# A change to a kernel

A Trainium2 kernel in raw Bass. Each change is traced through the code before it is run; then its result is given, and at the end why.

## The inputs

From the reference program:

~~~python
kernel_name = 'mk_seq_postln_d1_jaxref_r8_5fa99a'
_drawn_inputs = setup_inputs
def setup_inputs(seed: int=0):
    np.random.seed(seed)
    _w = jnp.asarray
    def _L0_attn_setup():
        import jax, jax.numpy as jnp
        import numpy as np
        from jax import lax
        D_MODEL, D_STATE, D_CONV, EXPAND = (128, 16, 4, 2)
        D_INNER = EXPAND * D_MODEL
        B, L = (2, 256)
        key = jax.random.key(seed)
        ks = jax.random.split(key, 8)
        s_in = 1.0 / np.sqrt(D_MODEL)
        s_xp = 1.0 / np.sqrt(D_INNER)
        x = jax.random.normal(ks[0], (B, L, D_MODEL), dtype=jnp.float32)
        W_in = jax.random.uniform(ks[1], (2 * D_INNER, D_MODEL), minval=-s_in, maxval=s_in)
        conv_w = jax.random.uniform(ks[2], (D_INNER, 1, D_CONV), minval=-0.5, maxval=0.5)
        conv_b = jax.random.uniform(ks[3], (D_INNER,), minval=-0.5, maxval=0.5)
        W_xproj = jax.random.uniform(ks[4], (1 + 2 * D_STATE, D_INNER), minval=-s_xp, maxval=s_xp)
        W_dt = jax.random.uniform(ks[5], (D_INNER, 1), minval=-1.0, maxval=1.0)
        b_dt = jax.random.uniform(ks[6], (D_INNER,), minval=-1.0, maxval=1.0)
        A_log = jnp.log(jnp.broadcast_to(jnp.arange(1, D_STATE + 1, dtype=jnp.float32), (D_INNER, D_STATE)))
        D = jnp.ones((D_INNER,), dtype=jnp.float32)
        W_out = jax.random.uniform(ks[7], (D_MODEL, D_INNER), minval=-s_xp, maxval=s_xp)
        return {'x': x, 'W_in': W_in, 'conv_w': conv_w, 'conv_b': conv_b, 'W_xproj': W_xproj, 'W_dt': W_dt, 'b_dt': b_dt, 'A_log': A_log, 'D': D, 'W_out': W_out}
    _L0_attn_in = _L0_attn_setup()
    def _L0_ffn_setup():
        import jax, jax.numpy as jnp
        import numpy as np
        D_MODEL = 128
        HIDDEN = 512
        N_EXPERTS = 8
        TOP_K = 2
        key = jax.random.key(seed)
        k_x, k_r, k_w1, k_w2 = jax.random.split(key, 4)
        x = jax.random.normal(k_x, (2, 128, D_MODEL), dtype=jnp.float32)
        Wr = jax.random.normal(k_r, (D_MODEL, N_EXPERTS), dtype=jnp.float32) * 0.02
        W1 = jax.random.normal(k_w1, (N_EXPERTS, D_MODEL, HIDDEN), dtype=jnp.float32) * 0.02
        W2 = jax.random.normal(k_w2, (N_EXPERTS, HIDDEN, D_MODEL), dtype=jnp.float32) * 0.02
        return {'x': x, 'Wr': Wr, 'W1': W1, 'W2': W2}
    _L0_ffn_in = _L0_ffn_setup()
    _d = {'L0_attn_x': _L0_attn_in['x'], 'L0_attn_W_in': _L0_attn_in['W_in'], 'L0_attn_conv_w': _L0_attn_in['conv_w'], 'L0_attn_conv_b': _L0_attn_in['conv_b'], 'L0_attn_W_xproj': _L0_attn_in['W_xproj'], 'L0_attn_W_dt': _L0_attn_in['W_dt'], 'L0_attn_b_dt': _L0_attn_in['b_dt'], 'L0_attn_A_log': _L0_attn_in['A_log'], 'L0_attn_D': _L0_attn_in['D'], 'L0_attn_W_out': _L0_attn_in['W_out'], 'L0_ffn_Wr': _L0_ffn_in['Wr'], 'L0_ffn_W1': _L0_ffn_in['W1'], 'L0_ffn_W2': _L0_ffn_in['W2']}
    _x0 = _d['L0_attn_x']
    _d['L0_attn_x'] = jax.random.normal(jax.random.fold_in(jax.random.key(seed), 1), (8, 512, 128), dtype=_x0.dtype)
    del _x0
    return _d
def setup_inputs(seed=0):
    import zlib
    import numpy as np
    out = dict(_drawn_inputs(seed))
    spreads = {'L0_attn_D': (1.0, 0.6)}
    factors = {'L0_attn_W_xproj': 8.0, 'L0_attn_W_dt': 8.0, 'L0_attn_b_dt': 8.0, 'L0_attn_A_log': 8.0}
    for name, (base, spread) in spreads.items():
        noise = np.random.default_rng([zlib.crc32(name.encode()), seed]).standard_normal(out[name].shape)
        drawn = base * np.exp(spread * noise) if base else spread * noise
        out[name] = jnp.asarray(drawn.astype(out[name].dtype))
    for name, factor in factors.items():
        out[name] = (out[name] * factor).astype(out[name].dtype)
    return out
~~~

## The kernel

This version passes the check below. Parts that the changes do not touch are left out, as marked.

~~~python
import concourse.bass as bass
from concourse import mybir
from contextlib import ExitStack
F32 = mybir.dt.float32
BF16 = mybir.dt.bfloat16
ALU = mybir.AluOpType
ACT = mybir.ActivationFunctionType
P = 128
B, L, DM = 8, 512, 128
DI, NS, KC = 256, 16, 4
NH = DI // P
TT = L // P
NT = B * TT
EPS = 1e-5
NE, HID = 8, 512
HC = HID // P
RING = 8
NSL = -(-(NT + NE - 1) // RING) * RING
STAGE = 4
XW = DM + 2
NTOK = NT * P
GT = 4
NG = NT // GT
LOG_PQ = [(1.0093576036046876, 1.1060657414085027), (-0.08225355201896584, 3.257478545131043),
          (-1.42473938465796, 2.7021118179052617), (-2.321691391327299, 0.43240818485899907)]
LOG_C = 0.005232626352594947
class Batch:
    def __init__(self, pair, base):
        self.pair, self.base = pair, base
        self.n = 2 * pair + base
        self.turn = pair + base // 2
        self.par = base % 2
        self.first = isinstance(pair, int) and self.n == 0
    def step(self, d):
        return Batch(self.pair, self.base + d)
    def unit(self, s):
        return self.n * NS + s
class Tile:
    def __init__(self, ring, base):
        self.n = RING * ring + base
        self.const = isinstance(self.n, int)
        self.k, self.turn = base % RING, ring + base // RING
        self.s = base % STAGE
        self.sturn = RING // STAGE * ring + base // STAGE
def wait(eng, sem, value):
    if isinstance(value, int) and value <= 0:
        return
    eng.wait_ge(sem, value)
def build(nc, x, xT, winN, winzT, conv_w, conv_b, wxT, w_dt, b_dt, a_log, d_skip, woutT, wr, w1, w2, out):
    ctx = ExitStack()
    with ctx:
        def sb(name, shape, dt=F32):
            return ctx.enter_context(nc.sbuf_tensor(name, shape, dt))
        def pb(name, shape, dt=F32):
            return ctx.enter_context(nc.psum_tensor(name, shape, dt))
        def sem(name):
            return ctx.enter_context(nc.semaphore(name))
        win_nat = sb("win_nat", [P, NH, DM])
        winz = sb("winz", [P, DI])
# ... lines 60 to 65 left out
        A = sb("A", [P, NH, NS])
# ... lines 67 to 70 left out
        wconv = sb("wconv", [P, NH, KC, P])
        wbc = sb("wbc", [P, NH, 3, 2 * NS])
        wdtb = sb("wdtb", [P, NH, P])
        pick = sb("pick", [96, 2 * NS, P], BF16)
        rows = sb("rows", [P, 2 * NS])
        logp = sb("logp", [P, len(LOG_PQ)])
        half_neg = sb("half_neg", [P, TT])
        xTb = sb("xTb", [P, 2, KC - 1 + L])
        xtok = sb("xtok", [P, 2, TT, DM])
        cx = sb("cx", [P, NH, L])
        xc = sb("xc", [P, 2, NH, L])
# ... lines 82 to 88 left out
        parts = sb("parts", [96, 2, L], BF16)
# ... lines 90 to 98 left out
        NB4 = 4
        da = sb("da", [P, NB4, NH, L])
        hs = sb("hs", [P, NB4, NH, L])
        hc = sb("hc", [P, NB4, NH, L])
        csb = sb("csb", [P, NB4, L])
        x1 = sb("x1", [P, NT, XW])
        w1_sb = hs[:, :, :, :].rearrange("p b h t -> p (b h t)")
        w2_sb = hc[:, :, :, :].rearrange("p b h t -> p (b h t)")
# ... lines 107 to 110 left out
        xs_sb = room[:, rows_at:turned_at].rearrange("p (i c) -> p i c", c=XW)
        xsT = room[:, turned_at:res_at].rearrange("p (i c) -> p i c", c=P)
        res = room[:, res_at:res_at + STAGE * DM].rearrange("p (i c) -> p i c", c=DM)
        wr_sb = sb("wr_sb", [P, NE])
        zero = sb("zero", [P, XW])
        tri = sb("tri", [P, P], BF16)
        ones = sb("ones", [P, P], BF16)
# ... lines 118 to 146 left out
        toki = sb("toki", [P, NT], mybir.dt.int32)
        ones_f = sb("ones_f", [P, NE])
        trif = sb("trif", [P, P])
        iot = sb("iot", [P, NT, NE], mybir.dt.int32)
        tnoi = sb("tnoi", [1, NSL, NE], mybir.dt.int32)
        xs_d = nc.dram_tensor("sorted_tokens", (NSL * P, XW), F32, kind="Internal").ap()
        BU = [pb(f"BU{i}", [P, NH, L]) for i in range(2)]
        CB = pb("CB", [P, L])
        Y = pb("Y", [P, NH, L])
        PJ = pb("PJ", [P, L])
# ... lines 157 to 161 left out
        s_prep = sem("dve_prep")
# ... lines 163 to 165 left out
        s_xT = [sem(f"xT_in{i}") for i in range(2)]
# ... lines 167 to 177 left out
        s_bc = sem("bc_ready")
        s_hi = sem("bc_high")
        s_rest = sem("bc_rest")
        s_mid = sem("bc_mid")
        s_lo = sem("bc_low")
        s_z = sem("z_ready")
        s_zr = sem("z_copied")
        s_sz = sem("silu_z_ready")
        s_B = sem("B_spread")
        s_C = sem("C_spread")
        s_Cc = sem("C_copied")
        s_a = sem("decay_ready")
        s_ub = sem("ub_ready")
        s_h = sem("h_ready")
        s_hc = sem("hc_ready")
# ... lines 193 to 196 left out
        s_oa = sem("residual_added")
# ... lines 198 to 205 left out
        s_zs = sem("zero_made")
        s_zf = sem("sorted_tokens_cleared")
        s_carry = sem("carry_ones")
        s_iot = sem("index_patterns")
        s_tri = sem("route_constants")
        s_xTp = sem("x1_transposed")
        s_xTc = sem("x1_transpose_copied")
# ... lines 213 to 237 left out
        def sequences(eng, body, last):
            body(Batch(0, 0))
            with eng.Fori(0, (B - 2) // 2) as pair:
                body(Batch(pair, 1))
                body(Batch(pair, 2))
            last(Batch(0, B - 1))
        def sorted_tiles(eng, step):
            for i in range(RING):
                step(lambda d, i=i: Tile(0, i + d))
            with eng.Fori(1, NSL // RING - 1) as ring:
                for i in range(RING):
                    step(lambda d, i=i: Tile(ring, i + d))
            for i in range(RING):
                step(lambda d, i=i: Tile(NSL // RING - 1, i + d))
        @block.sync
        def _(sp):
            for dst, src in ((win_nat[:, :, :], winN), (winz[:, :], winzT), (cw[:, :, :], conv_w),
                             (cb[:, :], conv_b), (wx[:, :, :], wxT), (wdt[:, :], w_dt), (bdt[:, :], b_dt),
                             (alog[:, :, :], a_log), (dsk[:, :], d_skip), (wout[:, :, :], woutT),
                             (wr_sb[:, :], wr)):
                sp.dma_start(dst, src).then_inc(s_w, 16)
            sp.wait_ge(s_zs, 1)
            sp.dma_start(xs_d.rearrange("(j p) c -> p j c", p=P),
                         zero[:, :].unsqueeze(1).to_broadcast([P, NSL, XW])).then_inc(s_zf, 16)
            def load(b):
                wait(sp, s_z, 2 * (b.n - 1))
                sp.dma_start(xTb[:, b.par, KC - 1:], xT[:, bass.ds(b.n, 1), :].rearrange("p a t -> p (a t)")).then_inc(s_xT[b.par], 16)
                wait(sp, s_oa, b.n - 1)
                sp.dma_start(xtok[:, b.par, :, :], x[:, bass.ds(b.n * TT, TT), :]).then_inc(s_xt[b.par], 16)
            load(Batch(0, 0))
            load(Batch(0, 1))
            with sp.Fori(0, (B - 2) // 2) as pair:
                load(Batch(pair, 2))
                load(Batch(pair, 3))
            sp.wait_ge(s_hc, B * NS)
            sp.dma_start(w1_sb.rearrange("p (e h) -> p e h", e=NE), w1).then_inc(s_we, 16)
            sp.wait_ge(s_y, B * NS * NH)
            sp.dma_start(w2_sb.rearrange("p (e k c) -> p e k c", e=NE, k=HC), w2).then_inc(s_we, 16)
            def load_tile(j):
                wait(sp, s_r2, j.n - RING + 1)
                wait(sp, s_num, j.n - RING + 1)
                sp.dma_start(xs_sb[:, j.k, :], xs_d[bass.ds(j.n * P, P), :]).then_inc(s_xs[j.k], 16)
            sp.wait_ge(s_sc, 16 * NT)
            for j in range(RING):
                load_tile(Tile(0, j))
            def step(tile):
                j = tile(RING)
                if not j.const or j.n < NSL:
                    load_tile(j)
            sorted_tiles(sp, step)
        @block.tensor
        def _(pe):
            pe.wait_ge(s_diag, NH * KC)
            pe.wait_ge(s_w, 176)
            for h in range(NH):
                if h:
                    pe.wait_ge(s_wcc, h)
                for k in range(KC):
                    last = nc.tensor.matmul(PJ[:, k * P:(k + 1) * P], win_nat[:, h, :], diagw[:, h, k, :],
                                            start=True, stop=True)
                last.then_inc(s_wcp, 1)
            pe.wait_ge(s_wcc, NH)
            def conv(b, h, taps=range(KC)):
                if 0 in taps:
                    if h == 0:
                        pe.wait_ge(s_xT[b.par], 16 * (b.turn + 1))
                        wait(pe, s_zr, 2 * b.n)
                    else:
                        pe.wait_ge(s_cx, 2 * b.n + 1)
                for k in taps:
                    last = nc.tensor.matmul(PJ[:, :], wconv[:, h, k, :], xTb[:, b.par, k:k + L],
                                            start=(k == 0), stop=(k == KC - 1))
                if KC - 1 in taps:
                    last.then_inc(s_conv, 1)
            def dt(b):
                pe.wait_ge(s_xc, b.n + 1)
                for h in range(NH):
                    last = nc.tensor.matmul(PJ[:, :], wdtb[:, h, :], xc[:, b.par, h, :],
                                            start=(h == 0), stop=(h == NH - 1))
                last.then_inc(s_dt, 1)
            def bc(b):
                pe.wait_ge(s_dtu, 4 * (b.n + 1))
                for h in range(NH):
                    last = nc.tensor.matmul(PJ[0:96, :], wbc[:, h, :, :].rearrange("p a s -> p (a s)"),
                                            xc[:, b.par, h, :], start=(h == 0), stop=(h == NH - 1))
                last.then_inc(s_bc, 1)
            def z(b, h):
                if h == 0:
                    pe.wait_ge(s_rest, b.n + 1)
                    wait(pe, s_oa, b.n - 1)
                else:
                    pe.wait_ge(s_zr, 2 * b.n + 1)
                nc.tensor.matmul(PJ[:, :], winz[:, h * P:(h + 1) * P], xTb[:, b.par, KC - 1:],
                                 start=True, stop=True).then_inc(s_z, 1)
            def out_proj(b, after_rest, tiles=range(TT)):
                if 0 in tiles:
                    pe.wait_ge(s_yg, b.n + 1)
                if after_rest:
                    pe.wait_ge(s_rest, b.n + 3)
                for j in tiles:
                    for h in range(NH):
                        last = nc.tensor.matmul(PJ[:, j * P:(j + 1) * P], yg[:, h, j * P:(j + 1) * P],
                                                wout[:, h, :], start=(h == 0), stop=(h == NH - 1))
                if TT - 1 in tiles:
                    last.then_inc(s_o, 1)
            def spread_b(b, s, h):
                m = NH * b.unit(s) + h
                if s == 0 and h == 0:
                    pe.wait_ge(s_lo, b.n + 1)
                wait(pe, s_h, m - 3)
                nc.tensor.matmul(BU[s % 2][:, h, :], pick[:, s, :], parts[:, b.par, :],
                                 start=True, stop=True).then_inc(s_B, 1)
            def spread_c(b, s):
                n = b.unit(s)
                if s == 0:
                    pe.wait_ge(s_lo, b.n + 1)
                wait(pe, s_Cc, n)
                nc.tensor.matmul(CB[:, :], pick[:, NS + s, :], parts[:, b.par, :],
                                 start=True, stop=True).then_inc(s_C, 1)
            def y_sum(b, s, h):
                n = b.unit(s)
                if s == 0:
                    wait(pe, s_y2, 0 if b.first else 2 * b.n + h - 1)
                pe.wait_ge(s_hc, n + 1)
                nc.tensor.matmul(Y[:, h, :], ident[:, :], hc[:, s % NB4, h, :],
                                 start=(s == 0), stop=(s == NS - 1)).then_inc(s_y, 1)
            pe.wait_ge(s_pick, 1)
            pe.wait_ge(s_prep, 3)
            first = Batch(0, 0)
            conv(first, 0)
            conv(first, 1)
            dt(first)
            bc(first)
            z(first, 0)
            z(first, 1)
            spread_c(first, 0)
            spread_c(first, 1)
            YLAG = 4
            def half_slot(b, s, h, more):
                spread_b(b, s, h)
                if h == 0:
                    if s + 2 < NS:
                        spread_c(b, s + 2)
                    elif more:
                        spread_c(b.step(1), s + 2 - NS)
                if s >= YLAG:
                    y_sum(b, s - YLAG, h)
                elif not b.first:
                    y_sum(b.step(-1), s - YLAG + NS, h)
            def body(b):
                nb = b.step(1)
                for s in range(NS):
                    for h in range(NH):
                        half_slot(b, s, h, True)
                        if s in (0, 1):
                            conv(nb, 0, [2 * s + h])
                        if s in (3, 4):
                            conv(nb, 1, [2 * (s - 3) + h])
                        if s == 6 and h == 1:
                            dt(nb)
                        if s == 8 and h == 1:
                            bc(nb)
                        if s in (11, 12) and not b.first:
                            out_proj(b.step(-1), s == 11 and h == 0, [2 * (s - 11) + h])
                        if s == 13 and h == 1:
                            z(nb, 0)
                        if s == 15 and h == 1:
                            z(nb, 1)
            def last_body(b):
                for s in range(NS):
                    for h in range(NH):
                        half_slot(b, s, h, False)
                        if s in (6, 7):
                            if s == 6 and h == 0:
                                pe.wait_ge(s_zr, 2 * B)
                            out_proj(b.step(-1), False, [2 * (s - 6) + h])
                for s in range(NS - YLAG, NS):
                    for h in range(NH):
                        y_sum(b, s, h)
                pe.wait_ge(s_Cc, B * NS)
                pe.wait_ge(s_h, B * NS * NH)
                pe.wait_ge(s_tri, 7)
                for g in range(NG - 1):
                    turn_tokens(g)
                    if g:
                        logits(g - 1)
                logits(NG - 2)
                pe.wait_ge(s_oa, B - 1)
                out_proj(b, False)
            def turn_tokens(g):
                pe.wait_ge(s_x1, GT * (g + 1))
                wait(pe, s_xTc, g - 1)
                for i in range(GT):
                    last = nc.tensor.transpose(BU[0][:, g % 2, i * P:(i + 1) * P], x1[:, g * GT + i, 0:DM], ident[:, :])
                last.then_inc(s_xTp, 1)
            def logits(g):
                pe.wait_ge(s_xTc, g + 1)
                for i in range(GT):
                    t = g * GT + i
                    last = nc.tensor.matmul(CB[:, t * NE:(t + 1) * NE], x1T[:, g % 2, i * P:(i + 1) * P],
                                            wr_sb[:, :], start=True, stop=True)
                last.then_inc(s_lo8, 1)
# ... lines 440 to 447 left out
            def tile_in(j):
                pe.wait_ge(s_xs[j.k], 16 * (j.turn + 1))
                wait(pe, s_txc, j.n)
                nc.tensor.transpose(CB[:, 0:P], xs_sb[:, j.k, 0:DM], ident[:, :]).then_inc(s_tx, 1)
            def expert(j):
                return pe.value_load(exps[0:1, bass.ds(j.n, 1)], min_val=0, max_val=NE - 1)
            def up(j):
                e = expert(j)
                pe.wait_ge(s_txc, j.n + 1)
                wait(pe, s_ge, j.n - 1)
                nc.tensor.matmul(BU[0][:, j.k % 2, :], xsT[:, j.s, :], w1_sb[:, bass.ds(e * HID, HID)],
                                 start=True, stop=True).then_inc(s_m1, 1)
            def turn_hidden(j):
                pe.wait_ge(s_ge, j.n + 1)
                wait(pe, s_thc, j.n - 1)
                for c in range(HC):
                    last = nc.tensor.transpose(BU[1][:, j.k % 2, c * P:(c + 1) * P], hid[:, j.s, c * P:(c + 1) * P],
                                               ident[:, :])
                last.then_inc(s_th, 1)
# ... lines 467 to 475 left out
            def step(tile):
                j = tile(0)
                if not j.const or j.n + 2 < NSL:
                    tile_in(tile(2))
                if not j.const or j.n + 1 < NSL:
                    up(tile(1))
                turn_hidden(j)
                if not j.const or j.n >= 1:
                    down(tile(-1))
# ... lines 485 to 492 left out
        def _(act):
# ... lines 494 to 502 left out
            def copy_conv(b, h):
                act.wait_ge(s_conv, 2 * b.n + h + 1)
                nc.scalar.activation(cx[:, h, :], PJ[:, :], ACT.Identity, bias=cb[:, h:h + 1]).then_inc(s_cx, 1)
            def silu_x(b):
                act.wait_ge(s_cx, 2 * b.n + 2)
                wait(act, s_y2, 2 * (b.n - 1))
                nc.scalar.activation(xc[:, b.par, :, :], cx[:, :, :], ACT.Silu).then_inc(s_xc, 1)
            def silu_z(b):
                act.wait_ge(s_zr, 2 * b.n + 2)
                wait(act, s_yg, b.n - 1)
                nc.scalar.activation(sz[:, b.par, :, :], zraw[:, :, :], ACT.Silu).then_inc(s_sz, 1)
# ... lines 514 to 521 left out
            def softplus_exp(b):
                act.wait_ge(s_dtu, 4 * (b.n + 1))
                nc.scalar.activation(ex[:, :, :], ex[:, :, :], ACT.Exp, scale=-1.0).then_inc(s_e, 1)
            def square(b, i):
                act.wait_ge(s_e, b.n + 1)
                nc.scalar.activation(sq[:, i, :, :], ex[:, :, :], ACT.Square, bias=logp[:, i:i + 1]).then_inc(s_sq, 1)
            def bc_high(b):
                act.wait_ge(s_bc, b.n + 1)
                wait(act, s_B, (b.n - 1) * NS * NH)
                wait(act, s_C, (b.n - 1) * NS)
                nc.scalar.copy(parts[:, b.par, :], PJ[0:96, :]).then_inc(s_hi, 1)
            def bc_mid(b):
                act.wait_ge(s_rest, b.n + 1)
                nc.scalar.copy(parts[32:64, b.par, :], rest[32:64, :]).then_inc(s_mid, 1)
                wait(act, s_lo, b.n)
                nc.scalar.copy(mid[64:96, :], rest[64:96, :]).then_inc(s_mid, 1)
            def copy_z(b, h):
                act.wait_ge(s_z, 2 * b.n + h + 1)
                wait(act, s_sz, b.n)
                nc.scalar.copy(zraw[:, h, :], PJ[:, :]).then_inc(s_zr, 1)
            def decay(b, s):
                n = b.unit(s)
                if s == 0:
                    act.wait_ge(s_dl, b.n + 1)
                for h in range(NH):
                    wait(act, s_h, NH * (n - NB4) + h + 1)
                    nc.scalar.activation(da[:, s % NB4, h, :], delta[:, b.par, h, :], ACT.Exp,
                                         scale=A[:, h, s:s + 1]).then_inc(s_a, 1)
            def copy_c(b, s):
                n = b.unit(s)
                act.wait_ge(s_C, n + 1)
                wait(act, s_hc, n - NB4 + 1)
                nc.scalar.copy(csb[:, s % NB4, :], CB[:, :]).then_inc(s_Cc, 1)
            first = Batch(0, 0)
            copy_conv(first, 0)
            copy_conv(first, 1)
# ... lines 558 to 560 left out
            for i in range(4):
                square(first, i)
            bc_high(first)
            bc_mid(first)
            copy_z(first, 0)
            copy_z(first, 1)
            def body(b):
                nb = b.step(1)
                for s in range(NS):
                    decay(b, s)
                    copy_c(b, s)
                    if s == 1 and not b.first:
                        copy_z(b, 1)
                    if s == 4:
                        copy_conv(nb, 0)
                    if s == 7:
                        copy_conv(nb, 1)
                        silu_z(b)
                        silu_x(nb)
                    if s == 9:
                        softplus_in(nb)
                    if s == 10:
                        softplus_exp(nb)
                        square(nb, 0)
                    if s == 11:
                        square(nb, 1)
                        square(nb, 2)
                        bc_high(nb)
                    if s == 12:
                        square(nb, 3)
                    if s == 13:
                        bc_mid(nb)
                    if s == 15:
                        copy_z(nb, 0)
            def last_body(b):
                for s in range(NS):
                    decay(b, s)
                    copy_c(b, s)
                    if s == 1:
                        copy_z(b, 1)
                    if s == 4:
                        silu_z(b)
            sequences(act, body, last_body)
            for g in range(NG):
                act.wait_ge(s_xTp, g + 1)
                wait(act, s_lo8, g - 1)
                nc.scalar.copy(x1T[:, g % 2, :], BU[0][:, g % 2, :]).then_inc(s_xTc, 1)
            act.wait_ge(s_dd, 1)
            nc.scalar.activation(wtop[:, :], m2[:, :], ACT.Exp).then_inc(s_ed, 1)
            def copy_tile(j):
                act.wait_ge(s_tx, j.n + 1)
                wait(act, s_m1, j.n - STAGE + 1)
                nc.scalar.copy(xsT[:, j.s, :], CB[:, 0:P]).then_inc(s_txc, 1)
            def gelu(j):
                act.wait_ge(s_m1, j.n + 1)
                wait(act, s_th, j.n - STAGE + 1)
                nc.scalar.activation(hid[:, j.s, :], BU[0][:, j.k % 2, :], ACT.Gelu).then_inc(s_ge, 1)
            def step(tile):
                j = tile(0)
                if not j.const or j.n + 2 < NSL:
                    copy_tile(tile(2))
                if not j.const or j.n + 1 < NSL:
                    gelu(tile(1))
# ... lines 624 to 628 left out
        def _(dve):
# ... lines 630 to 633 left out
                    nc.vector.tensor_scalar(diagw[:, h, k, :], ident[:, :], cw[:, h, k:k + 1], None,
                                            ALU.mult).then_inc(s_diag, 1)
            dve.wait_ge(s_iot, 5)
            nc.vector.tensor_copy(x1[:, :, DM + 1:DM + 2], toki[:, :].unsqueeze(2)).then_inc(s_tri, 1)
            nc.vector.memset(ones[:, :], 1.0).then_inc(s_tri, 1)
            dve.wait_ge(s_iot, 4)
            nc.vector.tensor_copy(tri[:, :], trif[:, :]).then_inc(s_tri, 1)
            nc.vector.tensor_copy(key8[:, :, :], iot[:, :, :]).then_inc(s_tri, 1)
            nc.vector.tensor_copy(tno[:, :, :], tnoi[:, :, :]).then_inc(s_tri, 1)
            nc.vector.memset(ones_f[:, :], 1.0).then_inc(s_tri, 1)
            nc.vector.memset(carry[:, :, :], 1.0).then_inc(s_carry, 1)
            dve.wait_ge(s_carry, 1)
            nc.vector.memset(carry[:, :, 0:1], 0.0).then_inc(s_tri, 1)
            for i, (p, _) in enumerate(LOG_PQ):
                nc.vector.memset(logp[:, i:i + 1], p)
            nc.vector.memset(xTb[:, :, 0:KC - 1], 0.0).then_inc(s_prep, 1)
            for i in range(3):
                last = nc.vector.tensor_copy(wbc[:, :, i, :], wx[:, :, 1:])
            last.then_inc(s_prep, 1)
            nc.vector.tensor_copy(wdtb[:, :, :], wx[:, :, 0:1].to_broadcast([P, NH, P])).then_inc(s_prep, 1)
            dve.wait_ge(s_rows, 5)
            nc.vector.tensor_copy(pick[:, :, :], rows[0:96, :].unsqueeze(2).to_broadcast([96, 2 * NS, P])).then_inc(s_pick, 1)
            def bc_rest(b):
                dve.wait_ge(s_hi, b.n + 1)
                wait(dve, s_mid, 2 * b.n)
                nc.vector.tensor_tensor(rest[:, :], PJ[0:96, :], parts[:, b.par, :], ALU.subtract).then_inc(s_rest, 1)
            def bc_low(b):
                dve.wait_ge(s_mid, 2 * b.n + 2)
                nc.vector.tensor_tensor(parts[64:96, b.par, :], rest[64:96, :], mid[64:96, :],
                                        ALU.subtract).then_inc(s_lo, 1)
            def log_step(b, i):
                dve.wait_ge(s_sq, 4 * b.n + i + 1)
                if i:
                    dve.wait_ge(s_lg, 4 * b.n + i)
                before = ex[:, :, :] if i == 0 else sq[:, i - 1, :, :]
                nc.vector.scalar_tensor_tensor(sq[:, i, :, :], sq[:, i, :, :], LOG_PQ[i][1], before,
                                               ALU.add, ALU.mult).then_inc(s_lg, 1)
            def make_delta(b):
                dve.wait_ge(s_lg, 4 * b.n + 4)
                wait(dve, s_a, (b.n - 1) * NS * NH)
                nc.vector.scalar_tensor_tensor(delta[:, b.par, :, :], sq[:, 3, :, :], LOG_C, relu[:, :, :],
                                               ALU.mult, ALU.add).then_inc(s_dl, 1)
            def make_u(b):
                dve.wait_ge(s_dl, b.n + 1)
                nc.vector.tensor_tensor(u[:, b.par, :, :], delta[:, b.par, :, :], xc[:, b.par, :, :],
                                        ALU.mult).then_inc(s_u, 1)
            def make_ub(b, s, h):
                if s == 0 and h == 0:
                    dve.wait_ge(s_u, b.n + 1)
                dve.wait_ge(s_B, NH * b.unit(s) + h + 1)
                nc.vector.tensor_tensor(BU[s % 2][:, h, :], BU[s % 2][:, h, :], u[:, b.par, h, :],
                                        ALU.mult).then_inc(s_ub, 1)
# ... lines 686 to 693 left out
            def unit(b, s, more):
                make_ub(b, s, 1)
                scan(b, s, 0)
                if s + 1 < NS:
                    make_ub(b, s + 1, 0)
                elif more:
                    make_ub(b.step(1), 0, 0)
                scan(b, s, 1)
            def add_skip(b):
                wait(dve, s_yg, b.n)
                for h in range(NH):
                    dve.wait_ge(s_y, ((b.n + 1) * NS - 1) * NH + h + 1)
                    nc.vector.scalar_tensor_tensor(y2[:, h, :], xc[:, b.par, h, :], dsk[:, h:h + 1], Y[:, h, :],
                                                   ALU.mult, ALU.add).then_inc(s_y2, 1)
            def add_residual(b):
                dve.wait_ge(s_o, b.n + 1)
                dve.wait_ge(s_xt[b.par], 16 * (b.turn + 1))
                wait(dve, s_x1, TT * b.n)
                nc.vector.tensor_tensor(rs[:, :, :].rearrange("p j c -> p (j c)"), PJ[:, :],
                                        xtok[:, b.par, :, :].rearrange("p j c -> p (j c)"),
                                        ALU.add).then_inc(s_oa, 1)
            def stats(b):
                dve.wait_ge(s_oa, b.n + 1)
                for j in range(TT):
                    nc.vector.bn_stats(st[:, j, :], rs[:, j, :]).then_inc(s_st, 1)
# ... lines 719 to 727 left out
            def normalize(b):
                dve.wait_ge(s_rstd, b.n + 1)
                for j in range(TT):
                    nc.vector.tensor_scalar(x1[:, bass.ds(b.n * TT + j, 1), 0:DM].rearrange("p a c -> p (a c)"),
                                            rs[:, j, :], mv[:, j, 0:1], rstd[:, j:j + 1],
                                            ALU.subtract, ALU.mult).then_inc(s_x1, 1)
# ... lines 734 to 741 left out
            def body(b):
                nb = b.step(1)
                post = not b.first
                for s in range(NS):
                    unit(b, s, True)
                    if s == 2 and post:
                        add_skip(b.step(-1))
                    if 8 <= s < 12:
                        log_step(nb, s - 8)
                    if s == 9:
                        bc_rest(nb)
                    if s == 11:
                        bc_low(nb)
                    if s == 12:
                        make_delta(nb)
                    if s == 13:
                        make_u(nb)
                    if s == 10 and post:
                        add_residual(b.step(-1))
                    if s == 12 and post:
                        stats(b.step(-1))
                    if s == 13 and post:
                        mean_var(b.step(-1))
                    if s == 15 and post:
                        normalize(b.step(-1))
            def last_body(b):
                for s in range(NS):
                    unit(b, s, False)
                    if s == 2:
                        add_skip(b.step(-1))
                    if s == 8:
                        add_residual(b.step(-1))
                    if s == 9:
                        stats(b.step(-1))
                    if s == 10:
                        mean_var(b.step(-1))
                    if s == 12:
                        normalize(b.step(-1))
                add_skip(b)
                add_residual(b)
                stats(b)
                mean_var(b)
                normalize(b)
            sequences(dve, body, last_body)
            steps = [0]
            def link(ins):
                steps[0] += 1
                ins.then_inc(s_rt, 1)
                dve.wait_ge(s_rt, steps[0])
            def per_tile(a):
                return a.unsqueeze(2).to_broadcast([P, NT, NE])
            AX = mybir.AxisListType.X
            dve.wait_ge(s_lo8, NG)
            dve.wait_ge(s_tri, 7)
            link(nc.vector.tensor_copy(lgt[:, :, :].rearrange("p t e -> p (t e)"), CB[:, 0:NT * NE]))
            link(nc.vector.tensor_reduce(m1[:, :], lgt[:, :, :], axis=AX, op=ALU.max))
            link(nc.vector.tensor_tensor(key[:, :, :], lgt[:, :, :], per_tile(m1[:, :]), ALU.is_equal))
# ... lines 799 to 830 left out
            def copy_hidden(j):
                dve.wait_ge(s_th, j.n + 1)
                wait(dve, s_m2, j.n - STAGE + 1)
                nc.vector.tensor_copy(hidT[:, j.s, :], BU[1][:, j.k % 2, :]).then_inc(s_thc, 1)
            def add_expert(j):
                dve.wait_ge(s_m2, j.n + 1)
                wait(dve, s_out[j.s], 16 * j.sturn)
                nc.vector.scalar_tensor_tensor(res[:, j.s, :], Y[:, j.k % 2, 0:DM], xs_sb[:, j.k, DM:DM + 1],
                                               xs_sb[:, j.k, 0:DM], ALU.mult, ALU.add).then_inc(s_r2, 1)
            def stats2(j):
                dve.wait_ge(s_r2, j.n + 1)
                nc.vector.bn_stats(st2[:, j.s, :], res[:, j.s, :]).then_inc(s_st2, 1)
                dve.wait_ge(s_st2, j.n + 1)
                nc.vector.tensor_copy(num[:, j.s:j.s + 1], xs_sb[:, j.k, DM + 1:DM + 2]).then_inc(s_num, 1)
                nc.vector.bn_aggr(mv2[:, j.s, :], st2[:, j.s, :]).then_inc(s_mv2, 1)
            def variance2(j):
                dve.wait_ge(s_mv2, j.n + 1)
                wait(dve, s_pw, j.n - STAGE + 1)
                nc.vector.tensor_scalar(ve2[:, j.s:j.s + 1], mv2[:, j.s, 1:2], EPS, None, ALU.add).then_inc(s_ve2, 1)
            def final_norm(j):
                dve.wait_ge(s_pw, j.n + 1)
                nc.vector.tensor_scalar(res[:, j.s, :], res[:, j.s, :], mv2[:, j.s, 0:1], rs2[:, j.s:j.s + 1],
                                        ALU.subtract, ALU.mult).then_inc(s_fin, 1)
            def step(tile):
                j = tile(0)
                if not j.const or j.n + 1 < NSL:
                    copy_hidden(tile(1))
                add_expert(j)
                if not j.const or j.n >= 2:
                    final_norm(tile(-2))
                stats2(j)
                variance2(j)
# ... lines 863 to 867 left out
        def _(pool):
# ... lines 869 to 880 left out
            pool.wait_ge(s_zc, 1)
            nc.gpsimd.memset(zero[:, DM + 1:DM + 2], float(NTOK)).then_inc(s_zs, 1)
            nc.gpsimd.iota(iot[:, :, :], pattern=[[0, NT], [-1, NE]], base=NE, channel_multiplier=0).then_inc(s_iot, 1)
            nc.gpsimd.memset(trif[:, :], 1.0).then_inc(s_iot, 1)
            pool.wait_ge(s_iot, 2)
            nc.gpsimd.affine_select(out=trif[:, :], in_=trif[:, :], compare_op=ALU.is_gt, fill=0.0, base=0,
                                    pattern=[[1, P]], channel_multiplier=-1).then_inc(s_iot, 1)
            pool.wait_ge(s_iot, 3)
            nc.gpsimd.iota(tnoi[:, :, :], pattern=[[1, NSL], [0, NE]], base=0, channel_multiplier=0).then_inc(s_iot, 1)
            nc.gpsimd.iota(toki[:, :], pattern=[[P, NT]], base=0, channel_multiplier=1).then_inc(s_iot, 1)
            pool.wait_ge(s_iot, 5)
            def times_c(b, s):
                n = b.unit(s)
                pool.wait_ge(s_h, NH * (n + 1))
                pool.wait_ge(s_Cc, n + 1)
                wait(pool, s_y, NH * (n - NB4 + 1))
                nc.gpsimd.tensor_tensor(hc[:, s % NB4, :, :], hs[:, s % NB4, :, :],
                                        csb[:, s % NB4, :].unsqueeze(1).to_broadcast([P, NH, L]),
                                        ALU.mult).then_inc(s_hc, 1)
            def gate(b):
                pool.wait_ge(s_y2, 2 * (b.n + 1))
                pool.wait_ge(s_sz, b.n + 1)
                wait(pool, s_o, b.n)
                nc.gpsimd.tensor_tensor(yg[:, :, :], y2[:, :, :], sz[:, b.par, :, :], ALU.mult).then_inc(s_yg, 1)
            def norm(b):
                wait(pool, s_x1, TT * b.n)
                pool.wait_ge(s_ve, 2 * b.n + 2)
                nc.gpsimd.tensor_tensor(rstd[:, :], vare[:, :], half_neg[:, :], ALU.pow).then_inc(s_rstd, 1)
            def body(b):
                post = not b.first
                for s in range(NS):
                    times_c(b, s)
                    if s == 3 and post:
                        gate(b.step(-1))
                    if s == 13 and post:
                        norm(b.step(-1))
            def last_body(b):
                for s in range(NS):
                    times_c(b, s)
                    if s == 3:
                        gate(b.step(-1))
                    if s == 11:
                        norm(b.step(-1))
                gate(b)
                norm(b)
            sequences(pool, body, last_body)
            pool.wait_ge(s_slot, 1)
            pool.wait_ge(s_wt, 1)
            pool.wait_ge(s_zf, 16)
            pool.wait_ge(s_x1, NT)
            for t in range(NT):
                nc.gpsimd.indirect_dma_start(xs_d, bass.IndirectOffsetOnAxis(ap=slot[:, t:t + 1], axis=0),
                                             x1[:, t, :], None).then_inc(s_sc, 16)
            def scatter(n):
                pool.wait_ge(s_fin, n + 1)
                pool.wait_ge(s_num, n + 1)
                nc.gpsimd.indirect_dma_start(out, bass.IndirectOffsetOnAxis(ap=num[:, n % STAGE:n % STAGE + 1], axis=0),
                                             res[:, n % STAGE, :], None, bounds_check=NTOK - 1,
                                             oob_is_err=False).then_inc(s_out[n % STAGE], 16)
# ... lines 940 to 950 left out
def kernel(**inputs):
# ... lines 952 to 975 left out
    args = [nc.dram_tensor(f"in_{k}", v.shape, mybir.dt.from_np(v.dtype), kind="ExternalInput").ap()
            for k, v in arrays.items()]
    out = nc.dram_tensor("out_dram", (NTOK, DM), F32, kind="ExternalOutput").ap()
# ... lines 979 to 982 left out
~~~

## The check

Each version is built for the chip and then run in the instruction-level simulator with its race detector on. The run must end, and the outputs must be finite and agree with the reference within bounds. A version can fail by a data race, a semaphore race, a deadlock, NaN or inf, wrong values, a read of memory that it has not written, or a refusal by the build. The simulator fills memory that was never written with NaN and refuses most reads of bytes that still belong to an earlier tile. The race detector takes semaphore waits and drains, with what follows from them, as order. Queue order serves between TensorE's matmuls and transposes, except in the row-tile case below; on another engine it does not order a compute instruction's write after an earlier compute instruction's read, whatever the distance. It also counts as data races, when nothing orders them, two engines on one PSUM bank and 32-partition quadrant, reads included; two matmuls from different row tiles of one tiling mode into one bank and quadrant; and two Pool instructions in which different Q7 cores both read or both write the same 16 partitions, the cores being counted from each operand's start partition. A wait on an engine's compute instruction covers its earlier compute instructions. Most reads of SBUF or PSUM bytes last written under another tensor's name are refused, padding included.

## Change 1, to the kernel above

~~~diff
--- before.py
+++ after.py
@@ -75,7 +75,6 @@
         rows = sb("rows", [P, 2 * NS])
         logp = sb("logp", [P, len(LOG_PQ)])
         half_neg = sb("half_neg", [P, TT])
-        xTb = sb("xTb", [P, 2, KC - 1 + L])
         xtok = sb("xtok", [P, 2, TT, DM])
         cx = sb("cx", [P, NH, L])
         xc = sb("xc", [P, 2, NH, L])
@@ -100,6 +99,7 @@
         da = sb("da", [P, NB4, NH, L])
         hs = sb("hs", [P, NB4, NH, L])
         hc = sb("hc", [P, NB4, NH, L])
+        crow = sb("crow", [2 * NS, 2, L])
         csb = sb("csb", [P, NB4, L])
         x1 = sb("x1", [P, NT, XW])
         w1_sb = hs[:, :, :, :].rearrange("p b h t -> p (b h t)")
@@ -111,6 +111,9 @@
         xs_sb = room[:, rows_at:turned_at].rearrange("p (i c) -> p i c", c=XW)
         xsT = room[:, turned_at:res_at].rearrange("p (i c) -> p i c", c=P)
         res = room[:, res_at:res_at + STAGE * DM].rearrange("p (i c) -> p i c", c=DM)
+        xflat = x1[:, :, :].rearrange("p t c -> p (t c)")
+        xTs = x1[:, :, :].rearrange("p (b t) c -> p b (t c)", b=B)
+        XS = TT * XW
         wr_sb = sb("wr_sb", [P, NE])
         zero = sb("zero", [P, XW])
         tri = sb("tri", [P, P], BF16)
@@ -149,6 +152,7 @@
         trif = sb("trif", [P, P])
         iot = sb("iot", [P, NT, NE], mybir.dt.int32)
         tnoi = sb("tnoi", [1, NSL, NE], mybir.dt.int32)
+        c_d = nc.dram_tensor("C_rows", (2, NS, L), F32, kind="Internal").ap()
         xs_d = nc.dram_tensor("sorted_tokens", (NSL * P, XW), F32, kind="Internal").ap()
         BU = [pb(f"BU{i}", [P, NH, L]) for i in range(2)]
         CB = pb("CB", [P, L])
@@ -184,8 +188,9 @@
         s_zr = sem("z_copied")
         s_sz = sem("silu_z_ready")
         s_B = sem("B_spread")
-        s_C = sem("C_spread")
-        s_Cc = sem("C_copied")
+        s_cr = sem("C_rows_ready")
+        s_cd = sem("C_rows_in_dram")
+        s_C = [sem(f"C_spread{i}") for i in range(NB4)]
         s_a = sem("decay_ready")
         s_ub = sem("ub_ready")
         s_h = sem("h_ready")
@@ -206,6 +211,7 @@
         s_zs = sem("zero_made")
         s_zf = sem("sorted_tokens_cleared")
         s_carry = sem("carry_ones")
+        s_tok = sem("numbers_in_rows")
         s_iot = sem("index_patterns")
         s_tri = sem("route_constants")
         s_xTp = sem("x1_transposed")
@@ -251,24 +257,41 @@
                 step(lambda d, i=i: Tile(NSL // RING - 1, i + d))
         @block.sync
         def _(sp):
+            sp.dma_start(xTs[:, 0, KC - 1:KC - 1 + L], xT[:, 0, :]).then_inc(s_xT[0], 16)
             for dst, src in ((win_nat[:, :, :], winN), (winz[:, :], winzT), (cw[:, :, :], conv_w),
                              (cb[:, :], conv_b), (wx[:, :, :], wxT), (wdt[:, :], w_dt), (bdt[:, :], b_dt),
                              (alog[:, :, :], a_log), (dsk[:, :], d_skip), (wout[:, :, :], woutT),
                              (wr_sb[:, :], wr)):
                 sp.dma_start(dst, src).then_inc(s_w, 16)
+            sp.dma_start(xTs[:, 1:, KC - 1:KC - 1 + L], xT[:, 1:, :]).then_inc(s_xT[1], 16)
             sp.wait_ge(s_zs, 1)
             sp.dma_start(xs_d.rearrange("(j p) c -> p j c", p=P),
                          zero[:, :].unsqueeze(1).to_broadcast([P, NSL, XW])).then_inc(s_zf, 16)
-            def load(b):
-                wait(sp, s_z, 2 * (b.n - 1))
-                sp.dma_start(xTb[:, b.par, KC - 1:], xT[:, bass.ds(b.n, 1), :].rearrange("p a t -> p (a t)")).then_inc(s_xT[b.par], 16)
+            def load_tokens(b):
                 wait(sp, s_oa, b.n - 1)
                 sp.dma_start(xtok[:, b.par, :, :], x[:, bass.ds(b.n * TT, TT), :]).then_inc(s_xt[b.par], 16)
-            load(Batch(0, 0))
-            load(Batch(0, 1))
-            with sp.Fori(0, (B - 2) // 2) as pair:
-                load(Batch(pair, 2))
-                load(Batch(pair, 3))
+            def c_out(b):
+                sp.wait_ge(s_cr, b.n + 1)
+                sp.dma_start(c_d[b.par], crow[NS:2 * NS, b.par, :]).then_inc(s_cd, 16)
+            def spread_c(b, s):
+                if s == 0:
+                    sp.wait_ge(s_cd, 16 * (b.n + 1))
+                wait(sp, s_hc, b.unit(s) - NB4 + 1)
+                sp.dma_start(csb[:, s % NB4, :],
+                             c_d[b.par, s:s + 1, :].to_broadcast([P, L])).then_inc(s_C[s % NB4], 16)
+            load_tokens(Batch(0, 0))
+            c_out(Batch(0, 0))
+            def body(b):
+                for s in range(NS):
+                    spread_c(b, s)
+                    if s == 12:
+                        load_tokens(b.step(1))
+                    if s == 14:
+                        c_out(b.step(1))
+            def last_body(b):
+                for s in range(NS):
+                    spread_c(b, s)
+            sequences(sp, body, last_body)
             sp.wait_ge(s_hc, B * NS)
             sp.dma_start(w1_sb.rearrange("p (e h) -> p e h", e=NE), w1).then_inc(s_we, 16)
             sp.wait_ge(s_y, B * NS * NH)
@@ -300,12 +323,15 @@
             def conv(b, h, taps=range(KC)):
                 if 0 in taps:
                     if h == 0:
-                        pe.wait_ge(s_xT[b.par], 16 * (b.turn + 1))
+                        if b.first:
+                            pe.wait_ge(s_xT[0], 16)
+                        elif isinstance(b.n, int):
+                            pe.wait_ge(s_xT[1], 16)
                         wait(pe, s_zr, 2 * b.n)
                     else:
                         pe.wait_ge(s_cx, 2 * b.n + 1)
                 for k in taps:
-                    last = nc.tensor.matmul(PJ[:, :], wconv[:, h, k, :], xTb[:, b.par, k:k + L],
+                    last = nc.tensor.matmul(PJ[:, :], wconv[:, h, k, :], xflat[:, bass.ds(b.n * XS + k, L)],
                                             start=(k == 0), stop=(k == KC - 1))
                 if KC - 1 in taps:
                     last.then_inc(s_conv, 1)
@@ -324,16 +350,18 @@
             def z(b, h):
                 if h == 0:
                     pe.wait_ge(s_rest, b.n + 1)
+                    pe.wait_ge(s_cr, b.n + 1)
                     wait(pe, s_oa, b.n - 1)
                 else:
                     pe.wait_ge(s_zr, 2 * b.n + 1)
-                nc.tensor.matmul(PJ[:, :], winz[:, h * P:(h + 1) * P], xTb[:, b.par, KC - 1:],
+                nc.tensor.matmul(PJ[:, :], winz[:, h * P:(h + 1) * P], xflat[:, bass.ds(b.n * XS + KC - 1, L)],
                                  start=True, stop=True).then_inc(s_z, 1)
             def out_proj(b, after_rest, tiles=range(TT)):
                 if 0 in tiles:
                     pe.wait_ge(s_yg, b.n + 1)
                 if after_rest:
                     pe.wait_ge(s_rest, b.n + 3)
+                    pe.wait_ge(s_cr, b.n + 3)
                 for j in tiles:
                     for h in range(NH):
                         last = nc.tensor.matmul(PJ[:, j * P:(j + 1) * P], yg[:, h, j * P:(j + 1) * P],
@@ -347,13 +375,6 @@
                 wait(pe, s_h, m - 3)
                 nc.tensor.matmul(BU[s % 2][:, h, :], pick[:, s, :], parts[:, b.par, :],
                                  start=True, stop=True).then_inc(s_B, 1)
-            def spread_c(b, s):
-                n = b.unit(s)
-                if s == 0:
-                    pe.wait_ge(s_lo, b.n + 1)
-                wait(pe, s_Cc, n)
-                nc.tensor.matmul(CB[:, :], pick[:, NS + s, :], parts[:, b.par, :],
-                                 start=True, stop=True).then_inc(s_C, 1)
             def y_sum(b, s, h):
                 n = b.unit(s)
                 if s == 0:
@@ -370,16 +391,9 @@
             bc(first)
             z(first, 0)
             z(first, 1)
-            spread_c(first, 0)
-            spread_c(first, 1)
             YLAG = 4
             def half_slot(b, s, h, more):
                 spread_b(b, s, h)
-                if h == 0:
-                    if s + 2 < NS:
-                        spread_c(b, s + 2)
-                    elif more:
-                        spread_c(b.step(1), s + 2 - NS)
                 if s >= YLAG:
                     y_sum(b, s - YLAG, h)
                 elif not b.first:
@@ -414,9 +428,8 @@
                 for s in range(NS - YLAG, NS):
                     for h in range(NH):
                         y_sum(b, s, h)
-                pe.wait_ge(s_Cc, B * NS)
                 pe.wait_ge(s_h, B * NS * NH)
-                pe.wait_ge(s_tri, 7)
+                pe.wait_ge(s_tri, 6)
                 for g in range(NG - 1):
                     turn_tokens(g)
                     if g:
@@ -528,7 +541,6 @@
             def bc_high(b):
                 act.wait_ge(s_bc, b.n + 1)
                 wait(act, s_B, (b.n - 1) * NS * NH)
-                wait(act, s_C, (b.n - 1) * NS)
                 nc.scalar.copy(parts[:, b.par, :], PJ[0:96, :]).then_inc(s_hi, 1)
             def bc_mid(b):
                 act.wait_ge(s_rest, b.n + 1)
@@ -547,11 +559,11 @@
                     wait(act, s_h, NH * (n - NB4) + h + 1)
                     nc.scalar.activation(da[:, s % NB4, h, :], delta[:, b.par, h, :], ACT.Exp,
                                          scale=A[:, h, s:s + 1]).then_inc(s_a, 1)
-            def copy_c(b, s):
-                n = b.unit(s)
-                act.wait_ge(s_C, n + 1)
-                wait(act, s_hc, n - NB4 + 1)
-                nc.scalar.copy(csb[:, s % NB4, :], CB[:, :]).then_inc(s_Cc, 1)
+            def c_rows(b):
+                act.wait_ge(s_bc, b.n + 1)
+                for i in range(NB4):
+                    wait(act, s_C[i], 16 * (NS // NB4) * (b.n - 1))
+                nc.scalar.copy(crow[:, b.par, :], PJ[0:2 * NS, :]).then_inc(s_cr, 1)
             first = Batch(0, 0)
             copy_conv(first, 0)
             copy_conv(first, 1)
@@ -561,6 +573,7 @@
             for i in range(4):
                 square(first, i)
             bc_high(first)
+            c_rows(first)
             bc_mid(first)
             copy_z(first, 0)
             copy_z(first, 1)
@@ -568,7 +581,6 @@
                 nb = b.step(1)
                 for s in range(NS):
                     decay(b, s)
-                    copy_c(b, s)
                     if s == 1 and not b.first:
                         copy_z(b, 1)
                     if s == 4:
@@ -586,6 +598,7 @@
                         square(nb, 1)
                         square(nb, 2)
                         bc_high(nb)
+                        c_rows(nb)
                     if s == 12:
                         square(nb, 3)
                     if s == 13:
@@ -595,7 +608,6 @@
             def last_body(b):
                 for s in range(NS):
                     decay(b, s)
-                    copy_c(b, s)
                     if s == 1:
                         copy_z(b, 1)
                     if s == 4:
@@ -634,7 +646,6 @@
                     nc.vector.tensor_scalar(diagw[:, h, k, :], ident[:, :], cw[:, h, k:k + 1], None,
                                             ALU.mult).then_inc(s_diag, 1)
             dve.wait_ge(s_iot, 5)
-            nc.vector.tensor_copy(x1[:, :, DM + 1:DM + 2], toki[:, :].unsqueeze(2)).then_inc(s_tri, 1)
             nc.vector.memset(ones[:, :], 1.0).then_inc(s_tri, 1)
             dve.wait_ge(s_iot, 4)
             nc.vector.tensor_copy(tri[:, :], trif[:, :]).then_inc(s_tri, 1)
@@ -646,7 +657,7 @@
             nc.vector.memset(carry[:, :, 0:1], 0.0).then_inc(s_tri, 1)
             for i, (p, _) in enumerate(LOG_PQ):
                 nc.vector.memset(logp[:, i:i + 1], p)
-            nc.vector.memset(xTb[:, :, 0:KC - 1], 0.0).then_inc(s_prep, 1)
+            nc.vector.memset(xTs[:, :, 0:KC - 1], 0.0).then_inc(s_prep, 1)
             for i in range(3):
                 last = nc.vector.tensor_copy(wbc[:, :, i, :], wx[:, :, 1:])
             last.then_inc(s_prep, 1)
@@ -756,7 +767,7 @@
                         make_delta(nb)
                     if s == 13:
                         make_u(nb)
-                    if s == 10 and post:
+                    if s == 11 and post:
                         add_residual(b.step(-1))
                     if s == 12 and post:
                         stats(b.step(-1))
@@ -791,8 +802,9 @@
             def per_tile(a):
                 return a.unsqueeze(2).to_broadcast([P, NT, NE])
             AX = mybir.AxisListType.X
+            nc.vector.tensor_copy(x1[:, :, DM + 1:DM + 2], toki[:, :].unsqueeze(2)).then_inc(s_tok, 1)
             dve.wait_ge(s_lo8, NG)
-            dve.wait_ge(s_tri, 7)
+            dve.wait_ge(s_tri, 6)
             link(nc.vector.tensor_copy(lgt[:, :, :].rearrange("p t e -> p (t e)"), CB[:, 0:NT * NE]))
             link(nc.vector.tensor_reduce(m1[:, :], lgt[:, :, :], axis=AX, op=ALU.max))
             link(nc.vector.tensor_tensor(key[:, :, :], lgt[:, :, :], per_tile(m1[:, :]), ALU.is_equal))
@@ -892,7 +904,7 @@
             def times_c(b, s):
                 n = b.unit(s)
                 pool.wait_ge(s_h, NH * (n + 1))
-                pool.wait_ge(s_Cc, n + 1)
+                pool.wait_ge(s_C[s % NB4], 16 * (NS // NB4 * b.n + s // NB4 + 1))
                 wait(pool, s_y, NH * (n - NB4 + 1))
                 nc.gpsimd.tensor_tensor(hc[:, s % NB4, :, :], hs[:, s % NB4, :, :],
                                         csb[:, s % NB4, :].unsqueeze(1).to_broadcast([P, NH, L]),
@@ -926,6 +938,7 @@
             sequences(pool, body, last_body)
             pool.wait_ge(s_slot, 1)
             pool.wait_ge(s_wt, 1)
+            pool.wait_ge(s_tok, 1)
             pool.wait_ge(s_zf, 16)
             pool.wait_ge(s_x1, NT)
             for t in range(NT):
~~~

### Trace

1. Hunks in diff order.
   - `xTb` is removed. `crow` [32, 2, 512] is added, and `xflat`/`xTs` are views of `x1`, with XS = 4·130 = 520.
   - `c_d` (2, 16, 512) is added in DRAM. `s_C` becomes four semaphores, `s_Cc` goes, and `s_cr`, `s_cd`, `s_tok` are new.
   - sync: two xT loads, `load_tokens`, `c_out`, and a `spread_c` that broadcasts a DRAM row into `csb`.
   - PE: conv and z read `xflat`; z and out_proj also wait on `s_cr`; the CB spreads and the `s_Cc` waits go; the `s_tri` target drops from 7 to 6.
   - ACT: the `s_C` wait leaves bc_high, copy_c goes, and `c_rows` reads PJ[0:32] into crow.
   - DVE: the token-number copy moves to after the sequences and increments `s_tok`; the pad memset targets `xTs`; add_residual moves from s == 10 to 11.
   - Pool: times_c waits on `s_C[s % NB4]`, and the scatter waits on `s_tok`.

2. Space: `xTb` took 2·515·4 = 4120 bytes per partition and `crow` takes 2·512·4 = 4096. The total does not grow.

3. Do the xT bytes fit in `x1`, and are they written before they are read? Batch n owns columns 520n to 520n+519. The memset writes the first 3 and the DMA the next 512. conv with k = 3 reads 520n+3 to 520n+514, and z reads the same range. `pe.wait_ge(s_prep, 3)` covers the memset. Batch 0 waits `s_xT[0]`; batch 1 has an integer `b.n` and waits `s_xT[1]`, whose single DMA brings batches 1 to 7. Symbolic trips follow that wait on the PE queue. All of this carries the name `x1`. Initialisation holds.

4. Does normalize(b) overwrite xT of b while PE still reads it? Its writes go to tiles 4b to 4b+3. z(b,1) leads to `s_z`, copy_z, `s_zr`, silu_z, `s_sz`, gate, `s_yg`, out_proj, `s_o`, add_residual, then the statistics and `s_rstd`. conv(b) comes earlier on PE than z(b), so both reads are ordered before the overwrite.

5. Column DM+1 is now written after the DVE sequences. The last normalize waited on a chain that includes out_proj(7), after every conv and z. Pool's `pool.wait_ge(s_tok, 1)` precedes the scatter. `s_tri` had seven increments; losing the token copy leaves six, which matches both waits.

6. Slots of `csb`: unit 0 goes to slot 0, and unit 4 waits `s_hc` ≥ 1, so times_c of unit 0 has read it. times_c of batch n, step s waits 16·(4n + s//4 + 1): unit 0 waits 16, unit 4 waits 32, and unit 127 (n = 7, s = 15, slot 3) waits 16·32 = 512. One DMA is in flight per slot semaphore, because the next is held behind times_c, which itself waited for the full count. That satisfies the Trainium skill's "DMA: Bandwidth & Descriptors" page, which asks for one semaphore per in-flight slot.

7. Reuse of `c_d` and `crow`: c_rows(2) waits each `s_C[i]` ≥ 64, so all spreads of batch 0 have landed, and those followed `s_cd` ≥ 16. c_out(2) follows `s_cr` ≥ 3. The DRAM read-before-overwrite and the `crow` read-before-overwrite are both ordered. c_out of the next batch is issued only after the current batch's `s_cd` wait, so its counts do not mix.

8. Can the new sync order hang? In body b, load_tokens(b+1) after step 12 waits `s_oa` ≥ b, which is add_residual(b−1) at DVE step 11. That needs out_proj(b−1) finished after PE half-slot (12,1), whose spread_b waits 22 scans of this batch and whose y_sum needs times_c of step 8. `csb` up to step 12 has already been issued, and DVE has done 24 scans by then. c_out(b+1) at step 14 needs c_rows at ACT step 11, which needs only decay up to 11, bc(nb) and older `s_C` counts. No cycle appears in the printed lines; scan and softplus_in are partly left out.

9. PJ is [128, 512] fp32, exactly 2 KiB, one bank. `c_rows` is a new reader of it: `nc.scalar.copy(crow[:, b.par, :], PJ[0:2 * NS, :])`, partitions 0 to 31, quadrant 0. The next PE writers wait for it: z has `pe.wait_ge(s_cr, b.n + 1)`, and out_proj(b−1) waits `s_cr` ≥ b+2, which is c_rows(b+1). PE is ordered.

10. Is the other PJ reader ordered with c_rows? DVE's bc_rest, unchanged, has `dve.wait_ge(s_hi, b.n + 1)` and `wait(dve, s_mid, 2 * b.n)`, then reads `PJ[0:96, :]`, quadrants 0 to 2. `s_hi` is incremented by bc_high, and ACT issues `bc_high(nb)` then `c_rows(nb)`. So `s_hi` releases bc_rest just when c_rows is next on ACT. The `s_mid` count concerns the previous batch's bc_mid, earlier than this c_rows.

11. Could another DVE wait stand behind c_rows? At step 9 DVE has passed log_step(nb,0) and log_step(nb,1), which need square 0 and square 1; both precede bc_high on ACT. square 3 comes after c_rows, but its log_step is at DVE step 11, after bc_rest. Decays needed by step 9 precede ACT step 11. In the other direction, c_rows waits only on `s_bc` and `s_C`, never on `s_rest`; bc_mid's `s_rest` wait comes after c_rows. Neither direction is ordered.

12. For batch 0 the ACT order is the same: four squares, bc_high, c_rows, bc_mid. The DVE startup lines are left out, but bc_rest(first) must precede bc_mid's `s_rest` wait, and its own printed wait is `s_hi` ≥ 1. With the steady body, the pair recurs for every batch up to 7.

13. Two engines reading one bank and quadrant count as a race under the check, and the Trainium skill's "PSUM — Partial Sum Buffer" page says ScalarE-read against VectorE-read raises `PSUM_COLLISION`. Both copies cover 512 columns and are released by the same completion, so they overlap in practice as well as lacking order.

14. Remaining place: CB loses its copies but gains no early user; logits writes it first, at the end. The removed `s_C` wait in bc_high only protected `parts` from PE spreads that no longer exist; the `s_B` wait stays.

15. Weighed: the `x1` overlay, the DRAM round trip and the queue order close on printed waits. The ACT c_rows read and the DVE bc_rest read of PJ quadrant 0 stay unordered in every batch, and the forecast is a PSUM bank race reported there, probably in batch 0.

Verdict before the run: it fails with a data race (chance of passing: 4 in 100).

### Result

The version failed with a data race.

~~~text
PsumBankConflict: PSUM bank conflict (core 0): DVE READ(PJ) and the earlier Activation READ(PJ) both use PSUM bank 7, partitions 0-31, and nothing orders them: the earlier instruction is Activation instruction #18 and engine DVE is only synchronized with Activation instructions through #17.
Prior Instruction I-3252 : ACT TensorCopy wait:S[bc_ready]>=1 out=[dt.float32@crow_set:[[1024, 32], [1, 512]]] in=[dt.float32@PJ_set:[[512, 32], [1, 512]]]  update:S[C_rows_ready]++1
Current Instruction I-4180 : DVE TensorTensor wait:S[bc_high]>=1 out=[dt.float32@rest_set:[[512, 96], [1, 512]]] in=[dt.float32@PJ_set:[[512, 96], [1, 512]], dt.bfloat16@parts_set:[[1024, 96], [1, 512]]] op=AluOpType.subtract  update:S[bc_rest]++1
~~~

## Trying a fix

Steps 9 to 13 found this fault. The message's ACT read of PJ rows 0-31, instruction #18, is `c_rows`; the DVE subtract is `bc_rest`, released by `bc_high` at #17. A repair must make `bc_rest` wait on `s_cr`.

~~~diff
--- before.py
+++ after.py
@@ -667,4 +667,5 @@
             def bc_rest(b):
                 dve.wait_ge(s_hi, b.n + 1)
+                dve.wait_ge(s_cr, b.n + 1)
                 wait(dve, s_mid, 2 * b.n)
                 nc.vector.tensor_tensor(rest[:, :], PJ[0:96, :], parts[:, b.par, :], ALU.subtract).then_inc(s_rest, 1)
~~~

`bc_rest(b)` now follows `c_rows(b)`, whose increment makes `s_cr` b+1, in every batch. The new risk is a cycle, but `c_rows` waits only on `s_bc` and on `s_C` counts of two batches earlier, neither needing this `bc_rest`; ACT reaches it with decays that need only scans through unit 7. No space is added. A fault hidden behind the early stop, in the `x1` overlay or in left-out lines, remains possible, though the printed waits close. Chance of passing: 87 in 100.

The patched version passed the check.

The run passed, so the pair is ordered and no cycle appeared in the simulator; the patched version was not run on a chip. The patch cures the fault. The "must" before the diff is too strong: `c_rows` issued before `bc_high` would be covered by the `s_hi` wait, and a wait of `c_rows` on `s_rest` would order the pair the other way; neither was run. The patch gives up only the overlap of the two PJ reads, which the bank does not allow. The `s_hi` wait in `bc_rest` and the `s_cr` waits in `z` and `out_proj` are now implied; no run tested them alone, and the printed lines show no other place to mend.

## Why change 1 failed

The deciding rule comes from the check: two engines on one PSUM bank and quadrant, reads included, must be ordered. Before the change, ACT read PJ at this point only in `bc_high`, and the `s_hi` wait in `bc_rest` covered that read.

A chip would be harmed if the reads overlap (not run): the PSUM page measured ScalarE-read against VectorE-read raising `PSUM_COLLISION`, with mostly wrong data. The C values that reach DRAM are `crow[NS:2 * NS]`, inside that quadrant.

The trace in hindsight. Step 10 decided it: `s_hi` covers ACT only through `bc_high`, and step 11 showed that no other wait orders the pair. Two phrases in step 13 are false. "Both copies" is wrong because `bc_rest` is a subtract. "Released by the same completion" is wrong because `bc_rest` waits for `bc_high` through `s_hi`, whereas `c_rows` itself waits on `s_bc` and `s_C` and follows `bc_high` only by ACT's queue. The overlap claimed there was not timed.

Step 12's "the ACT order is the same" is also wrong for square 3: it precedes `bc_high` in batch 0 but follows `c_rows` in the steady body, as step 11 says; the order of `bc_high` and `c_rows` is the same in both. The first result settles the batch 0 doubt of steps 12 and 15. Step 12 rested partly on left-out startup lines, and step 8's absence of a cycle on printed lines only; the patched version ran to its end. These counts hold on recount: 24 scans against 22, 16·32 = 512, and six `s_tri` increments.

To carry over. When a second read of a PSUM bank is added on one engine behind an instruction whose semaphore releases another engine's read of the same bank and quadrant, check that a wait, or what follows from one, orders the new read and the other engine's read in one direction or the other, since even two reads conflict. A wait for the new read's own increment is one way; the old increment, which comes before the new read, does not cover it.
